# A change to a kernel

A Trainium2 kernel in raw Bass. Each change is traced through the code before it is run; then its result is given, and at the end why.

## The inputs

From the reference program:

~~~python
kernel_name = 'mk_decoder_postln_d1_seqx_r8_d9b96c'
~~~

The reference program's inputs, by name, type and shape:

~~~text
x: float32 [1, 1024, 128]
ctx_1024: float32 [1, 6404, 128]
L0_attn_U: float32 [128, 32]
L0_xattn_Wq: float32 [128, 128]
L0_xattn_bq: float32 [128]
L0_xattn_Wk: float32 [128, 128]
L0_xattn_bk: float32 [128]
L0_xattn_Wv: float32 [128, 128]
L0_xattn_bv: float32 [128]
L0_xattn_Wo: float32 [128, 128]
L0_xattn_bo: float32 [128]
L0_ffn_clip_x: float32 [1]
L0_ffn_clip_down: float32 [1]
L0_ffn_w_gate: float32 [352, 128]
L0_ffn_w_up: float32 [352, 128]
L0_ffn_w_down: float32 [128, 352]
~~~

## The kernel

This version passes the check below. Parts that the changes do not touch are left out, as marked.

~~~python
import math
from contextlib import ExitStack
import concourse.bass as bass
from concourse import mybir
F32 = mybir.dt.float32
BF16 = mybir.dt.bfloat16
I32 = mybir.dt.int32
ALU = mybir.AluOpType
ACT = mybir.ActivationFunctionType
AX = mybir.AxisListType
P = 128
D = 128
R = 32
T = 1024
TQ = T // P
HQ = 512
S = 6404
NT = -(-S // P)
LAST = S - (NT - 1) * P
CT = 3
NC = NT // CT
CK = CT * P
H = 16
DH = D // H
G = 4
NG = H // G
R2 = 2
G2 = G // R2
KR = 59
W2 = P // R2
K_LOAD = 16 * 3 * R2
Q_LOAD = 16 * 4 * R2
BU = 3
KS = 4
BPC = CT * G // BU
NP = 8
VPC = 4
AHEAD = 5
V_AHEAD = 2 * VPC
DVE_ROWS = 5
PHASES = NG * (T // HQ)
LAST_UNITS = (CT - 1) * G + 1
LAST_BPC = LAST_UNITS // BU
BPP = (NC - 1) * BPC + LAST_BPC
BLOCKS = PHASES * BPP
I = 352
IT = -(-I // P)
ISPANS = [(P, 0, 2), (I - 2 * P, 2, 3)]
EPS = 1e-5
QMAX = 127.0
ROUND = 1.5 * 2.0 ** 23
SCORE_LIMIT = 60.0
SCALE = float(DH) ** -0.5
LOG2E = math.log2(math.e)
QSCALE = SCALE * LOG2E
EW = 512
EH = EW // 2
E_BLOCK = BPC - 2
E_UNITS = NC - 2
EXP2_LEAD = 0x3aae0400
EXP2 = [753.2197875976562, 522.0919799804688, 180.93934631347656,
        41.8090705871582, 7.287810325622559]
E_MIN = -116.0
E_STEPS = 12
E_TAKEN = 4
assert NT == NC * CT and 2 * BPC == NP and NC % KS == 1 and NG % KS == 0 and LAST <= P // G
assert LAST_UNITS % BU == 0 and LAST_BPC == 3 and BLOCKS % NP == 0
def decoder_layer(nc, x, ctx_in, U, Wq, bq, Wk, bk, Wv, bv, Wo, bo, clip_x, clip_down,
                  w_gate, w_up, w_down, out, score_limit=SCORE_LIMIT):
    stack = ExitStack()
    with stack:
        def sb(name, shape, dt=F32):
            return stack.enter_context(nc.sbuf_tensor(name, shape, dt))
        def sem(name):
            return stack.enter_context(nc.semaphore(name))
        k_parts_dram = nc.dram_tensor("k_parts_dram", [NC, 3, P, CK], BF16, kind="Internal")
        q_parts_dram = nc.dram_tensor("q_parts_dram", [2, 3, P, HQ], BF16, kind="Internal")
        shift_dram = nc.dram_tensor("shift_dram", [2, NG, 3, G, HQ], BF16, kind="Internal")
        ps = stack.enter_context(nc.psum_tensor("ps", [P, 8, 512], F32))
        ACC = [6, 7]
# ... lines 81 to 122 left out
        bias_turned = sb("bias_turned", [2, D])
        k_parts = sb("k_parts", [P, 4, 3, CK], BF16)
        q_parts = sb("q_parts", [P, 2, 3, HQ], BF16)
        qf = sb("qf", [P, 2, HQ])
        qr = sb("qr", [P, 2, HQ])
        k_abs = sb("k_abs", [P, NC])
        q_abs = sb("q_abs", [P, 2])
        kq_max = sb("kq_max", [P, 3])
# ... lines 131 to 135 left out
        v_op = sb("v_op", [P, 2, CT, G * (DH + 1)])
        probs = sb("probs", [P, NP, BU, 512])
        e_t = sb("e_t", [P, EW])
        e_f = sb("e_f", [P, EW])
        e_u = sb("e_u", [P, EW])
        e_pow = sb("e_pow", [P, EW], I32)
        acc_sb = sb("acc_sb", [P, HQ])
        acc_t = sb("acc_t", [P, HQ // R, R])
        att_rden = sb("att_rden", [P, HQ // R])
        att_rows = sb("att_rows", [P, HQ])
# ... lines 146 to 166 left out
        act_s = sb("act_s", [P, 8])
        gu_s = sb("gu_s", [P, 2, IT])
        xq_t = sb("xq_t", [P, T], BF16)
        probs_flat = probs.rearrange("p n u t -> p (n u t)")
        attn_e = probs_flat[:, (NP * BU * 512 - TQ * T):].rearrange("p (j t) -> p j t", j=TQ)
        kr = probs[:, 0].rearrange("p u t -> p (u t)").rearrange("p (k t) -> p k t", k=4)
        hq = k_parts.rearrange("p a b c -> p (a b c)")[:, 0:IT * T].rearrange("p (i t) -> p i t", i=IT)
# ... lines 174 to 193 left out
        k_loaded = [sem(f"k_loaded{i}") for i in range(KS)]
        q_loaded = [sem("q_loaded0"), sem("q_loaded1")]
        v_staged = sem("v_staged")
        scores_done, probs_ready, values_done = sem("scores_done"), sem("probs_ready"), sem("values_done")
        acc_step, e_step, e_probs = sem("acc_step"), sem("e_step"), sem("e_probs")
        e_pow_ready = sem("e_pow_ready")
        att_ready, o_written = sem("att_ready"), sem("o_written")
        g_k_loaded, g_q_loaded = sem("g_k_loaded"), sem("g_q_loaded")
        g_scores_done, g_max_taken = sem("g_scores_done"), sem("g_max_taken")
# ... lines 203 to 205 left out
        class Chain:
            def __init__(self, engine, semaphore):
                self.engine, self.semaphore, self.count = engine, semaphore, 0
            def step(self, instruction):
                self.count += 1
                instruction.then_inc(self.semaphore, 1)
                self.engine.wait_ge(self.semaphore, self.count)
        x_rows = x.rearrange("a (p j) d -> (a p) j d", j=TQ)
        out_rows = out.rearrange("a (p j) d -> (a p) j d", j=TQ)
        ctx_flat = ctx_in.rearrange("a s d -> (a s) d")
        ctx_rows = ctx_flat[0:(NT - 1) * P, :].rearrange("(p j) d -> p j d", j=NT - 1)
        def row_bc(ap):
            v = ap.rearrange("(a n) -> a n", a=1)
            return bass.AP(v.tensor, v.offset, [[0, P], [1, ap.shape[0]]])
        def e_count(ph, c):
            return ph * E_UNITS + max(c - 1, 0) + 1
        def e_low(ap):
            return ap.bitcast(mybir.dt.int16).rearrange("p (t w) -> p t w", w=2)[:, :, 0]
        block = stack.enter_context(nc.Block())
        def load_k(sp, slot, chunk, group, signal, counter=None, count=None):
            src = k_parts_dram[chunk, 0, group, :]
            rows = P // (NG * R2)
            starts = [[sp.snap(src.offset + n * (P * CK) + r * (rows * CK)) for r in range(R2)]
                      for n in range(3)]
            if counter is not None:
                sp.wait_ge(counter, count)
            for r in range(R2):
                for part, (a, copies) in enumerate(((0, 3), (24, 3), (48, 1))):
                    sp.dma_start(k_op[W2 * r + a:W2 * r + a + DH * copies, slot, :, :
                                      ].rearrange("p i t -> p (i t)"),
                                 bass.AP(src.tensor, starts[part][r],
                                         [[G2 * CK, DH], [0, copies], [1, G2 * CK]])
                                 ).then_inc(signal, 16)
        def load_q(sp, slot, half, group_rows, group, signal, counter=None, count=None):
            src = q_parts_dram[half, 0, group_rows, :]
            rows = P // (NG * R2)
# ... lines 242 to 314 left out
            def load_ctx(c0, k):
                sp.dma_start(ctx_nat[:, k % 4], ctx_rows[:, bass.ds((c0 + k) * CT, CT), :]
                             ).then_inc(ctx_loaded[k % 4], 16)
            def store_k(c0, k):
                sp.wait_ge(k_parts_ready, c0 + (k + 1))
                sp.dma_start(k_parts_dram[c0 + k].rearrange("a p t -> p a t"), k_parts[:, k % 4]
                             ).then_inc(k_parts_written[k % 4], 16)
# ... lines 322 to 374 left out
            def all_written():
                for slot in range(4):
                    sp.wait_ge(k_parts_written[slot], 16 * len(range(slot, NC, 4)))
# ... lines 378 to 389 left out
                def load(slot, before, chunk, group):
                    load_k(sp, slot, chunk, slice(32 * group, 32 * group + 32), k_loaded[slot],
                           scores_done, before + AHEAD)
# ... lines 393 to 413 left out
        def _(pool):
# ... lines 415 to 435 left out
            def third_part(c0, k):
                pool.wait_ge(k_mid_ready, c0 + (k + 1))
                pool.tensor_tensor(k_parts[:, k % 4, 2, :], kr[:, k % 4, :], k_parts[:, k % 4, 1, :],
                                   ALU.subtract).then_inc(k_parts_ready, 1)
# ... lines 440 to 462 left out
            pool.tensor_tensor(
                x1_bo[:], x1[:],
                bass.AP(bo_bc[:].tensor, bo_bc[:].offset, [list(bo_bc[:].ap[0]), [0, TQ], [1, D]]),
                ALU.add).then_inc(x1_bo_ready, 1)
            def stage(slot, m, tile, head):
                pool.wait_ge(v_ready, NC + 1)
                pool.wait_ge(values_done, m * VPC + VPC)
                pool.tensor_copy(
                    v_op[:, slot].rearrange("p j (h d) -> p j h d", h=G),
                    v_all[:, bass.ds(tile, CT), head:head + G, :]).then_inc(v_staged, 1)
            def powers(ph, c):
                pool.wait_ge(e_step, E_STEPS * (e_count(ph, c) - 1) + 2)
                pool.tensor_scalar(e_pow[:], e_low(e_t[:]), float(2 ** 23), float(EXP2_LEAD),
                                   ALU.mult, ALU.add).then_inc(e_pow_ready, 1)
            for ph in range(PHASES):
                for c in range(NC):
                    m = ph * NC + c
                    stage(m % 2, m, c * CT, ph % NG * G)
                    if c != 1 and c < NC - 1:
                        powers(ph, c)
        @block.scalar
        def _(act):
            chain = Chain(act, act_step)
# ... lines 486 to 493 left out
            act.activation(y_sq[:], y_rhs[0:R, :], ACT.Square).then_inc(act_setup, 1)
            def turn_ctx(c0, k, first):
                act.wait_ge(ctx_turned, c0 + (k + 1))
                if not (first and k < 2):
                    act.wait_ge(v_projected, c0 + (k - 1))
                act.activation(ctx_t[:, k % 2, :], ps[:, k % 2, 0:CK], ACT.Copy).then_inc(ctx_t_ready, 1)
            def whole(c0, k, first):
                act.wait_ge(k_projected, c0 + (k + 1))
                if not (first and k < 2):
                    act.wait_ge(k_r_ready, c0 + (k - 1))
                act.activation(kf[:, k % 2, :], ps[:, 2 + k % 2, 0:CK], ACT.Identity,
                               bias=bias_cols[:, 0:1]).then_inc(kf_ready, 1)
            def first_part(c0, k, first):
                if not first:
                    act.wait_ge(k_parts_written[k % 4], c0 * 4 + 16 * (k // 4))
                act.wait_ge(kf_ready, c0 + (k + 1))
                act.activation(k_parts[:, k % 4, 0, :], kf[:, k % 2, :], ACT.Copy
                               ).then_inc(k_hi_ready, 1)
            def second_part(c0, k):
                act.wait_ge(k_r_ready, c0 + (k + 1))
                act.activation(k_parts[:, k % 4, 1, :], kr[:, k % 4, :], ACT.Copy
                               ).then_inc(k_mid_ready, 1)
            def prepare(c0, k, first, fresh):
                if not fresh or k >= 1:
                    if first and k == 1:
                        act.wait_ge(dve_setup, V_BIAS)
                    whole(c0, k - 1, first)
                turn_ctx(c0, k, first)
                if not fresh or k >= 1:
                    first_part(c0, k - 1, first)
                if not fresh or k >= 2:
                    second_part(c0, k - 2)
# ... lines 526 to 549 left out
            for half in range(2):
                act.wait_ge(pe_setup, SETUP_Q + half)
                chain.step(act.activation(qf[:, half, :], ps[:, 6 + half, :], ACT.Identity,
                                          bias=bias_cols[:, 1:2], scale=QSCALE))
                act.activation(q_parts[:, half, 0, :], qf[:, half, :], ACT.Copy).then_inc(act_setup, 1)
            with act.Fori(2, NC // 4) as r:
                for k in range(4):
# ... lines 557 to 563 left out
            act.wait_ge(k_parts_ready, NC)
            def exponentials(b, count, columns=BU * 512):
                act.wait_ge(scores_done, count)
                bank = BU * (b % 2)
                act.activation(probs[:, b % NP].rearrange("p u t -> p (u t)")[:, 0:columns],
                               ps[:, bank:bank + BU, :].rearrange("p u t -> p (u t)")[:, 0:columns],
                               ACT.Exp, scale=1.0 / LOG2E).then_inc(probs_ready, 1)
            def shared(s):
                return BU * 512 - EW if s == E_BLOCK else BU * 512
            for ph in range(PHASES):
                f = ph * BPP
                for s in range(BPC):
                    exponentials(f + s, f + (s + 1 + AHEAD), shared(s))
                for s in range(BPC, 2 * BPC):
                    exponentials(f + s, f + (s + 1 + AHEAD))
                with act.Fori(0, E_UNITS // 2) as r:
                    for s in range(2 * BPC, 4 * BPC):
                        exponentials(f + s, r * (2 * BPC) + (f + s + 1 + AHEAD), shared(s % BPC))
                for s in range((NC - 1) * BPC, BPP):
                    exponentials(f + s, f + (s + 1 + AHEAD))
            act.wait_ge(pe_tail, TAIL_ATT_T)
            act.activation(o_t[32 * (NG - 1):P, HQ:T], ps[32 * (NG - 1):P, 1, :], ACT.Copy
                           ).then_inc(act_tail, 1)
            act.preload_act_table(ACT.Sqrt)
            def norm(signal, target):
                act.wait_ge(dve_tail, signal)
                for j in range(DVE_ROWS, TQ):
                    last = act.activation(target[:, j, :], res[:, j, :], ACT.Identity,
                                          scale=rstd[:, j:j + 1], bias=shift[:, j:j + 1])
                return last
# ... lines 594 to 617 left out
        def spread(dve, js):
            for j in js:
                last = dve.bn_stats(stats[:, j, :], res[:, j, :])
            return last
        def moments(dve):
            for j in range(TQ):
                last = dve.bn_aggr(mean_var[:, j, :], stats[:, j, :])
            return last
        def normalise(dve, target, js):
            for j in js:
                last = dve.tensor_scalar(target[:, j, :], res[:, j, :], mean_var[:, j, 0:1],
                                         rstd[:, j:j + 1], ALU.subtract, ALU.mult)
            return last
        @block.vector
        def _(dve):
# ... lines 633 to 672 left out
            def ffn_weights():
                dve.wait_ge(ffn_w_loaded, FFN_LOADS)
                for rows, a, b in ISPANS:
                    dve.tensor_reduce(w_gu_max[0:rows, :, a:b], w_gu[0:rows, :, a:b, :], AX.X, ALU.max,
                                      apply_absolute_value=True)
                chain.step(dve.tensor_reduce(w_dn_s[:, 0:1], w_dn[:], AX.X, ALU.max,
                                             apply_absolute_value=True))
                for rows, a, b in ISPANS:
                    dve.tensor_scalar(w_gu_scale[0:rows, :, a:b], w_gu_max[0:rows, :, a:b], 1.0 / QMAX,
                                      None, ALU.mult)
                chain.step(dve.tensor_scalar(w_dn_s[:, 1:2], w_dn_s[:, 0:1], 1.0 / QMAX, None, ALU.mult))
                for rows, a, b in ISPANS:
                    dve.reciprocal(w_gu_inv[0:rows, :, a:b], w_gu_scale[0:rows, :, a:b])
                chain.step(dve.reciprocal(w_dn_s[:, 2:3], w_dn_s[:, 1:2]))
                each = [(w_gu[0:rows, n, i, :], w_gu_inv[0:rows, n, i:i + 1], w_gu_q[0:rows, n, i, :])
                        for rows, a, b in ISPANS for i in range(a, b) for n in range(2)]
                each.append((w_dn[:], w_dn_s[:, 2:3], w_dn_q[:]))
                for w, inv, _ in each:
                    last = dve.tensor_scalar(w, w, inv, QMAX, ALU.mult, ALU.min)
                chain.step(last)
                for w, _, _ in each:
                    last = dve.tensor_scalar(w, w, -QMAX - 1.0, ROUND, ALU.max, ALU.add)
                chain.step(last)
                for w, _, q in each:
                    last = dve.tensor_scalar(q, w, ROUND, None, ALU.subtract)
                dve.tensor_scalar(dn_diag[:], ident[:], w_dn_s[:, 1:2], None, ALU.mult)
                chain.step(last)
            ffn_weights()
            chain.step(dve.memset(gmax[:], 0.0))
            dve.wait_ge(attn_e_ready, TQ)
            chain.step(dve.reciprocal(attn_rden[:], attn_den[:]))
            dve.wait_ge(pe_setup, SETUP_OT)
            for j in range(TQ):
# ... lines 706 to 735 left out
            def largest():
                dve.wait_ge(k_abs_ready, NC)
                dve.tensor_reduce(kq_max[:, 0:1], k_abs[:], AX.X, ALU.max)
                chain.step(dve.tensor_reduce(kq_max[:, 1:2], q_abs[:], AX.X, ALU.max))
                dve.tensor_tensor(kq_max[:, 2:3], kq_max[:, 0:1], kq_max[:, 1:2], ALU.mult
                                  ).then_inc(dve_setup, 1)
# ... lines 742 to 753 left out
            dve.tensor_tensor(v_all[:, NT - 1].rearrange("p (g k) d -> p g k d", k=G),
                              v_all[:, NT - 1].rearrange("p (g k) d -> p g k d", k=G),
                              bass.AP(last_rows[:].tensor, last_rows[:].offset,
                                      [list(last_rows[:].ap[0]), [0, NG], [1, G], [0, DH + 1]]),
                              ALU.mult).then_inc(v_ready, 1)
            def add_acc(ph):
                dve.wait_ge(values_done, V_AHEAD + VPC * NC * (ph + 1))
                acc_chain.step(dve.tensor_copy(acc_sb[:], ps[:, ACC[0], :]))
                acc_chain.step(dve.tensor_tensor(acc_sb[:], acc_sb[:], ps[:, ACC[1], :], ALU.add))
            acc_chain = Chain(dve, acc_step)
            halves = (slice(0, EH), slice(EH, EW))
            def take(ph, c):
                block = ph * BPP + c * BPC + E_BLOCK
                bank = BU * (block % 2) + BU - 1
                done = E_STEPS * (e_count(ph, c) - 1)
                dve.wait_ge(scores_done, block + 1 + AHEAD)
                for cols in halves:
                    score = ps[:, bank, 512 - EW + cols.start:512 - EW + cols.stop]
                    dve.tensor_scalar(e_t[:, cols], score, E_MIN, ROUND, ALU.max, ALU.add
                                      ).then_inc(e_step, 1)
                for n, cols in enumerate(halves):
                    score = ps[:, bank, 512 - EW + cols.start:512 - EW + cols.stop]
                    dve.wait_ge(e_step, done + n + 1)
                    dve.scalar_tensor_tensor(out=e_f[:, cols], in0=score, scalar=E_MIN,
                                             in1=e_low(e_t[:, cols]), op0=ALU.max, op1=ALU.subtract
                                             ).then_inc(e_step, 1)
            def power(ph, c):
                block = ph * BPP + c * BPC + E_BLOCK
                done = E_STEPS * (e_count(ph, c) - 1)
                for i, a in enumerate(reversed(EXP2[1:])):
                    u = e_f if i == 0 else e_u
                    for n, cols in enumerate(halves):
                        dve.wait_ge(e_step, done + 2 + 2 * i + n + 1)
                        dve.scalar_tensor_tensor(out=e_u[:, cols], in0=u[:, cols], scalar=a,
                                                 in1=e_f[:, cols], op0=ALU.add, op1=ALU.mult
                                                 ).then_inc(e_step, 1)
                for n, cols in enumerate(halves):
                    dve.wait_ge(e_step, done + E_STEPS - 2 + n + 1)
                    dve.wait_ge(e_pow_ready, e_count(ph, c))
                    dve.scalar_tensor_tensor(
                        out=probs[:, block % NP, BU - 1, 512 - EW + cols.start:512 - EW + cols.stop],
                        in0=e_u[:, cols], scalar=EXP2[0], in1=e_pow[:, cols].bitcast(F32),
                        op0=ALU.add, op1=ALU.mult).then_inc(e_probs, 1)
            def turn_acc():
                acc_chain.step(dve.transpose(acc_t[:].rearrange("p n d -> p (n d)"), acc_sb[:]))
                acc_chain.step(dve.reciprocal(att_rden[:], acc_t[:, :, DH]))
                acc_chain.step(dve.tensor_tensor(
                    acc_t[:, :, 0:DH], acc_t[:, :, 0:DH],
                    bass.AP(att_rden[:].tensor, att_rden[:].offset,
                            [list(att_rden[:].ap[0]), [1, HQ // R], [0, DH]]), ALU.mult))
            for ph in range(PHASES):
                take(ph, 0)
                if ph:
                    add_acc(ph - 1)
                power(ph, 0)
                if ph:
                    turn_acc()
                    if ph > 1:
                        dve.wait_ge(o_written, 16 * G * (ph - 1))
                    dve.transpose(att_rows[:], acc_t[:].rearrange("p n d -> p (n d)")).then_inc(att_ready, 1)
                for c in range(2, NC - 1):
                    take(ph, c)
                    power(ph, c)
            dve.wait_ge(x1_bo_ready, 1)
            for b in range(2):
                dve.wait_ge(pe_tail, TAIL_WO[b])
# ... lines 820 to 846 left out
            def norm(std, target):
                dve.wait_ge(act_tail, std)
                chain.step(dve.reciprocal(rstd[:], rstd[:]))
                dve.scalar_tensor_tensor(out=shift[:], in0=mean_var[:, :, 0], scalar=-1.0, in1=rstd[:],
                                         op0=ALU.mult, op1=ALU.mult).then_inc(dve_tail, 1)
                normalise(dve, target, range(DVE_ROWS)).then_inc(dve_tail, 1)
# ... lines 853 to 855 left out
            def global_scale(column, signal):
                dve.wait_ge(pe_tail, signal)
                dve.tensor_reduce(gmax_row[:, column:column + 1], ps[0:1, 2, 0:P], AX.X, ALU.max
                                  ).then_inc(dve_tail, 1)
                dve.wait_ge(pe_tail, signal + 1)
                chain.step(dve.tensor_scalar(act_s[:, 2 * column:2 * column + 1], ps[:, 2, P:P + 1],
                                             sig[:, column:column + 1], None, ALU.mult))
                dve.reciprocal(act_s[:, 2 * column + 1:2 * column + 2],
                               act_s[:, 2 * column:2 * column + 1]).then_inc(dve_tail, 1)
# ... lines 865 to 917 left out
        def _(pe):
# ... lines 919 to 931 left out
            def turn(c0, k, first):
                pe.wait_ge(ctx_loaded[k % 4], c0 * 4 + 16)
                if not (first and k < 2):
                    pe.wait_ge(ctx_t_ready, c0 + (k - 1))
                for j in range(CT):
                    last = pe.transpose(ps[:, k % 2, P * j:P * j + P], ctx_nat[:, k % 4, j, :], ident[:])
                last.then_inc(ctx_turned, 1)
            def project(c0, k, first):
                pe.wait_ge(ctx_t_ready, c0 + (k + 1))
                if not (first and k < 2):
                    pe.wait_ge(kf_ready, c0 + (k - 1))
                    pe.wait_ge(v_ready, c0 + (k - 1))
                pe.matmul(ps[:, 2 + k % 2, 0:CK], wk_turned[:], ctx_t[:, k % 2, :],
                          start=True, stop=True).then_inc(k_projected, 1)
                for j in range(CT):
                    last = pe.matmul(ps[:, 4 + k % 2, P * j:P * j + P],
                                     ctx_t[:, k % 2, P * j:P * j + P], wv_sb[:], start=True, stop=True)
                last.then_inc(v_projected, 1)
            def prepare(c0, k):
                turn(c0, k, False)
                project(c0, k - 1, False)
# ... lines 953 to 971 left out
            def attend(j):
                pe.wait_ge(attn_e_ready, j + 1)
                for b in range(2):
                    last = pe.matmul(ps[:, 4 + b, :], x_nat[:, j, :], attn_e[:, j, HQ * b:HQ * b + HQ],
                                     start=(j == 0), stop=(j == TQ - 1), skip_group_check=True)
                if j == TQ - 1:
                    last.then_inc(attn_o_done, 1)
# ... lines 979 to 1034 left out
            def score(kslot, q, bank, j, k, a):
                i, r = divmod(k, R2)
                return pe.matmul(ps[a:a + P // G, bank, :],
                                 k_op[W2 * r:W2 * r + KR, kslot, i, P * j + a:P * j + a + P // G],
                                 q_op[W2 * r:W2 * r + KR, q, i, :], start=True, stop=True,
                                 skip_group_check=True)
            def scores(kslot, q, ph, last_chunk, s):
                banks = [BU * ((ph * BPP + s) % 2) + u for u in range(BU)]
                packed = last_chunk and s == LAST_BPC - 1
                if packed:
                    for k in range(0, G, R2):
                        score(kslot, q, banks[BU - 1], CT - 1, k, P // G * k)
                for u in range(BU - packed):
                    j, k = divmod(s * BU + u, G)
                    for a in range(0, P, P // G):
                        last = score(kslot, q, banks[u], j, k, a)
                if packed:
                    for k in range(1, G, R2):
                        last = score(kslot, q, banks[BU - 1], CT - 1, k, P // G * k)
                last.then_inc(scores_done, 1)
            def values(slot, first_block, j, last_chunk, count=1, first=False, a=0, b=HQ):
                packed = last_chunk and j == CT - 1
                for k in range(G):
                    block, u = divmod(j * G + (0 if packed else k), BU)
                    for h in range(R2):
                        if packed and h != k // G2:
                            continue
                        last = pe.matmul(ps[32 * k:32 * k + DH + 1, ACC[h], a:b],
                                         v_op[W2 * h:W2 * h + W2, slot, j, (DH + 1) * k:(DH + 1) * (k + 1)],
                                         probs[W2 * h:W2 * h + W2, (first_block + block) % NP, u, a:b],
                                         start=first, stop=True, skip_group_check=True)
                last.then_inc(values_done, count)
            def chunk(ph, c, i=None, reach=0):
                m = ph * NC + c
                q = ph % 2
                f = ph * BPP + c * BPC
                def at(count, step):
                    return count if i is None else pe.to_reg(i * (reach * step) + count)
                def wait(signal, count):
                    if i is not None:
                        pe.wait_ge(consts_ready, 1)
                    pe.wait_ge(signal, count)
                for s in range(LAST_BPC if c == NC - 1 else BPC):
                    if s == 0 and c:
                        wait(e_step, at(E_STEPS * (e_count(ph, c - 1) - 1) + E_TAKEN,
                                        E_STEPS))
                    wait(probs_ready, at(f + s + 1, BPC))
                    scores(m % KS, q, ph, c == NC - 1, s)
                    if s == 2 and m + 1 < PHASES * NC:
                        wait(k_loaded[(m + 1) % KS], at(K_LOAD * ((m + 1) // KS + 1), K_LOAD // KS))
                    if m == 0:
                        continue
                    slot = 1 - m % 2
                    if s == 0:
                        wait(v_staged, at(m, 1))
                    if c == 0:
                        if s < CT:
                            values(slot, f - LAST_BPC, s, True, count=2 if s == 1 else 1)
                    elif c == NC - 1:
                        if s == 2:
                            pe.wait_ge(e_probs, 2 * e_count(ph, c - 1))
                        values(slot, f - BPC, s, False, count=2 if s == 1 else 1)
                    elif s == 0:
                        if c == 1 and ph:
                            pe.wait_ge(acc_step, ACC_STEPS * (ph - 1) + 2)
                        values(slot, f - BPC, 0, False, first=c == 1)
                    elif s == 3:
                        wait(e_probs, at(2 * e_count(ph, c - 1), 2))
                        values(slot, f - BPC, 2, False)
                    else:
                        values(slot, f - BPC, 1, False, a=(s - 1) * (HQ // 2), b=s * (HQ // 2))
            pe.wait_ge(k_loaded[0], K_LOAD)
            for ph in range(PHASES):
                pe.wait_ge(q_loaded[ph % 2], Q_LOAD * (ph // 2 + 1))
                chunk(ph, 0)
                chunk(ph, 1)
                with pe.Fori(0, (NC - 5) // KS) as i:
                    for c in range(2, 2 + KS):
                        chunk(ph, c, i, KS)
                for c in range(NC - 3, NC):
                    chunk(ph, c)
            def project_out(half):
                for st in range(4):
                    j = 4 * half + st
                    last = pe.matmul(ps[:, WO_BANKS[half], P * st:P * st + P],
                                     o_t[:, P * j:P * j + P], wo_sb[:], start=True, stop=True)
                last.then_inc(pe_tail, 1)
            pe.wait_ge(o_written, 16 * G * NG)
            pe.wait_ge(probs_ready, BLOCKS + 1)
            project_out(0)
            pe.wait_ge(v_staged, PHASES * NC)
            for j in range(CT):
                pe.wait_ge(probs_ready, BLOCKS + min(j + 1, 2))
                values((PHASES * NC - 1) % 2, BLOCKS - LAST_BPC, j, True, count=2 if j == 1 else 1)
            pe.wait_ge(acc_step, LAST_ACC)
            for j in range(4):
                last = pe.transpose(ps[:, 0, P * j:P * j + P], acc_sb[:, P * j:P * j + P], ident[:])
# ... lines 1132 to 1158 left out
            def spread_max(column, at, first):
                pe.wait_ge(dve_tail, at)
                pe.transpose(ps[0:1, 2, 0:P], gmax[:, column:column + 1], ident[:]).then_inc(pe_tail, 1)
                pe.wait_ge(dve_tail, at + 1)
                pe.matmul(ps[:, 2, P:P + 1], ones_row[:], gmax_row[:, first:first + 1], start=True,
                          stop=True).then_inc(pe_tail, 1)
# ... lines 1165 to 1186 left out
W_LOADS = 16 * 6
FFN_LOADS = 16 * 7
SETUP_XT, SETUP_YT, SETUP_BIAS, SETUP_NROW, SETUP_NCOL, SETUP_OT, SETUP_X1T = 1, 2, 3, 4, 5, 6, 7
SETUP_Q = 8
SETUP_BOUND = 10
ACC_STEPS = 5
LAST_ACC = ACC_STEPS * (PHASES - 1) + 2
V_XT, V_Y, V_BIAS, V_YL, V_NROW, V_NORMS, V_RES, V_VAR, V_X1, V_KQ = 1, 2, 3, 4, 5, 6, 7, 8, 9, 10
ACT_SIG, ACT_OT, ACT_STD1, ACT_X1T, ACT_Q = 2, 3, 4, 5, 6
TAIL_WO, TAIL_ACC_T, TAIL_ATT_T = (1, 6), 2, 5
TAIL_DN_BC, TAIL_W_T, TAIL_MAX2, TAIL_GU, TAIL_MAX3, TAIL_DOWN = 3, 4, 7, 9, 15, 17
WO_BANKS = [2, 6]
TAIL_VAR2, TAIL_NORM2, TAIL_X2, TAIL_GM2, TAIL_S2, TAIL_XQ = 4, 7, 8, 9, 11, 12
TAIL_GU_FREE = 12
TAIL_GM3, TAIL_S3, TAIL_HQ, TAIL_VAR3, TAIL_NORM3, TAIL_OUT = 16, 18, 19, 22, 23, 24
ACT_STD2, ACT_X2, ACT_XR, ACT_SILU, ACT_HR, ACT_STD3, ACT_OUT = 2, 3, 4, 5, 8, 10, 11
_INS = ['x', 'ctx_1024', 'L0_attn_U', 'L0_xattn_Wq', 'L0_xattn_bq', 'L0_xattn_Wk', 'L0_xattn_bk',
        'L0_xattn_Wv', 'L0_xattn_bv', 'L0_xattn_Wo', 'L0_xattn_bo', 'L0_ffn_clip_x',
        'L0_ffn_clip_down', 'L0_ffn_w_gate', 'L0_ffn_w_up', 'L0_ffn_w_down']
def kernel(**inputs):
# ... lines 1207 to 1212 left out
    for name in _INS:
        a = _np.ascontiguousarray(inputs[name])
        arrays[f"in_{name}_dram"] = a
        args.append(nc.dram_tensor(f"in_{name}_dram", a.shape, _mybir.dt.from_np(a.dtype),
                                   kind="ExternalInput").ap())
    args.append(nc.dram_tensor("out_0_dram", (1, T, D), F32, kind="ExternalOutput").ap())
# ... lines 1219 to 1222 left out
~~~

## The check

Each version is built for the chip and then run in the instruction-level simulator with its race detector on. The run must end, and the outputs must be finite and agree with the reference within bounds. A version can fail by a data race, a semaphore race, a deadlock, NaN or inf, wrong values, a read of memory that it has not written, or a refusal by the build. The simulator fills memory that was never written with NaN and refuses most reads of bytes that still belong to an earlier tile. The race detector takes semaphore waits and drains, with what follows from them, as order. Queue order serves between TensorE's matmuls and transposes, except in the row-tile case below; on another engine it does not order a compute instruction's write after an earlier compute instruction's read, whatever the distance. It also counts as data races, when nothing orders them, two engines on one PSUM bank and 32-partition quadrant, reads included; two matmuls from different row tiles of one tiling mode into one bank and quadrant; and two Pool instructions in which different Q7 cores both read or both write the same 16 partitions, the cores being counted from each operand's start partition. A wait on an engine's compute instruction covers its earlier compute instructions. Most reads of SBUF or PSUM bytes last written under another tensor's name are refused, padding included.

## Change 1, to the kernel above

~~~diff
--- before.py
+++ after.py
@@ -55,15 +55,20 @@
 QSCALE = SCALE * LOG2E
 EW = 512
 EH = EW // 2
-E_BLOCK = BPC - 2
-E_UNITS = NC - 2
-EXP2_LEAD = 0x3aae0400
-EXP2 = [753.2197875976562, 522.0919799804688, 180.93934631347656,
-        41.8090705871582, 7.287810325622559]
+E_LOOP = 4
+E_TURN = ((0, 2), (1, 1), (2, 0), (2, 3), (3, 2))
+E_FIRST = 2
+E_AT = ([(0, 0)] + [(c + k, t) for c in range(E_FIRST, NC - 3, E_LOOP) for k, t in E_TURN] +
+        [(NC - 3, 2), (NC - 2, 1), (NC - 1, 0)])
+E_UNITS = len(E_AT)
+EXP2_OFF = 2
+EXP2_LEAD = 0x3a8bec00 - EXP2_OFF * 2 ** 23
+EXP2 = [9.525652885437012, 28.199888229370117, 45.54460906982422, 132.23011779785156]
 E_MIN = -116.0
-E_STEPS = 12
-E_TAKEN = 4
+E_STEPS = 4
+E_AHEAD = 2
 assert NT == NC * CT and 2 * BPC == NP and NC % KS == 1 and NG % KS == 0 and LAST <= P // G
+assert E_LOOP == KS and E_FIRST == 2
 assert LAST_UNITS % BU == 0 and LAST_BPC == 3 and BLOCKS % NP == 0
 def decoder_layer(nc, x, ctx_in, U, Wq, bq, Wk, bk, Wv, bv, Wo, bo, clip_x, clip_down,
                   w_gate, w_up, w_down, out, score_limit=SCORE_LIMIT):
@@ -123,8 +128,7 @@
         bias_turned = sb("bias_turned", [2, D])
         k_parts = sb("k_parts", [P, 4, 3, CK], BF16)
         q_parts = sb("q_parts", [P, 2, 3, HQ], BF16)
-        qf = sb("qf", [P, 2, HQ])
-        qr = sb("qr", [P, 2, HQ])
+        q_work = sb("q_work", [P, 4, HQ])
         k_abs = sb("k_abs", [P, NC])
         q_abs = sb("q_abs", [P, 2])
         kq_max = sb("kq_max", [P, 3])
@@ -136,9 +140,9 @@
         v_op = sb("v_op", [P, 2, CT, G * (DH + 1)])
         probs = sb("probs", [P, NP, BU, 512])
         e_t = sb("e_t", [P, EW])
-        e_f = sb("e_f", [P, EW])
-        e_u = sb("e_u", [P, EW])
-        e_pow = sb("e_pow", [P, EW], I32)
+        e_f0 = sb("e_f", [P, EW])
+        e_u0 = sb("e_u", [P, EW])
+        e_pow0 = sb("e_pow", [P, EW], I32)
         acc_sb = sb("acc_sb", [P, HQ])
         acc_t = sb("acc_t", [P, HQ // R, R])
         att_rden = sb("att_rden", [P, HQ // R])
@@ -167,6 +171,10 @@
         act_s = sb("act_s", [P, 8])
         gu_s = sb("gu_s", [P, 2, IT])
         xq_t = sb("xq_t", [P, T], BF16)
+        qf, qr = q_work[:, 0:2, :], q_work[:, 2:4, :]
+        e_f = [e_f0[:], q_work[:, 0, :]]
+        e_u = [e_u0[:], q_work[:, 1, :]]
+        e_pow = [e_pow0[:], q_work[:, 2, :].bitcast(I32)]
         probs_flat = probs.rearrange("p n u t -> p (n u t)")
         attn_e = probs_flat[:, (NP * BU * 512 - TQ * T):].rearrange("p (j t) -> p j t", j=TQ)
         kr = probs[:, 0].rearrange("p u t -> p (u t)").rearrange("p (k t) -> p k t", k=4)
@@ -196,7 +204,8 @@
         v_staged = sem("v_staged")
         scores_done, probs_ready, values_done = sem("scores_done"), sem("probs_ready"), sem("values_done")
         acc_step, e_step, e_probs = sem("acc_step"), sem("e_step"), sem("e_probs")
-        e_pow_ready = sem("e_pow_ready")
+        e_rounded, e_taken = sem("e_rounded"), sem("e_taken")
+        e_pow_ready, e_square_ready = sem("e_pow_ready"), sem("e_square_ready")
         att_ready, o_written = sem("att_ready"), sem("o_written")
         g_k_loaded, g_q_loaded = sem("g_k_loaded"), sem("g_q_loaded")
         g_scores_done, g_max_taken = sem("g_scores_done"), sem("g_max_taken")
@@ -217,8 +226,8 @@
         def row_bc(ap):
             v = ap.rearrange("(a n) -> a n", a=1)
             return bass.AP(v.tensor, v.offset, [[0, P], [1, ap.shape[0]]])
-        def e_count(ph, c):
-            return ph * E_UNITS + max(c - 1, 0) + 1
+        def e_count(ph, c, t):
+            return ph * E_UNITS + sum(at <= (c, t) for at in E_AT)
         def e_low(ap):
             return ap.bitcast(mybir.dt.int16).rearrange("p (t w) -> p t w", w=2)[:, :, 0]
         block = stack.enter_context(nc.Block())
@@ -470,16 +479,25 @@
                 pool.tensor_copy(
                     v_op[:, slot].rearrange("p j (h d) -> p j h d", h=G),
                     v_all[:, bass.ds(tile, CT), head:head + G, :]).then_inc(v_staged, 1)
-            def powers(ph, c):
-                pool.wait_ge(e_step, E_STEPS * (e_count(ph, c) - 1) + 2)
-                pool.tensor_scalar(e_pow[:], e_low(e_t[:]), float(2 ** 23), float(EXP2_LEAD),
+            def powers(ph, c, t):
+                n = e_count(ph, c, t)
+                f, u, pow2 = e_f[n % 2], e_u[n % 2], e_pow[n % 2]
+                if n > 2:
+                    pool.wait_ge(e_probs, E_AHEAD + 2 * (n - 2))
+                pool.wait_ge(e_rounded, 2 * n)
+                pool.tensor_scalar(pow2, e_low(e_t[:]), float(2 ** 23), float(EXP2_LEAD),
                                    ALU.mult, ALU.add).then_inc(e_pow_ready, 1)
+                pool.wait_ge(e_taken, 2 * n)
+                pool.scalar_tensor_tensor(out=u, in0=f, scalar=EXP2[0], in1=f, op0=ALU.add,
+                                          op1=ALU.mult).then_inc(e_square_ready, 1)
             for ph in range(PHASES):
                 for c in range(NC):
                     m = ph * NC + c
-                    stage(m % 2, m, c * CT, ph % NG * G)
-                    if c != 1 and c < NC - 1:
-                        powers(ph, c)
+                    for t in range(BPC):
+                        if t == 2:
+                            stage(m % 2, m, c * CT, ph % NG * G)
+                        if (c, t) in E_AT:
+                            powers(ph, c, t)
         @block.scalar
         def _(act):
             chain = Chain(act, act_step)
@@ -568,19 +586,20 @@
                 act.activation(probs[:, b % NP].rearrange("p u t -> p (u t)")[:, 0:columns],
                                ps[:, bank:bank + BU, :].rearrange("p u t -> p (u t)")[:, 0:columns],
                                ACT.Exp, scale=1.0 / LOG2E).then_inc(probs_ready, 1)
-            def shared(s):
-                return BU * 512 - EW if s == E_BLOCK else BU * 512
+            def chunk(ph, c, i=None):
+                f = ph * BPP + c * BPC
+                for t in range(LAST_BPC if c == NC - 1 else BPC):
+                    count = f + t + 1 + AHEAD
+                    exponentials(f + t, count if i is None else i * (E_LOOP * BPC) + count,
+                                 BU * 512 - EW if (c, t) in E_AT else BU * 512)
             for ph in range(PHASES):
-                f = ph * BPP
-                for s in range(BPC):
-                    exponentials(f + s, f + (s + 1 + AHEAD), shared(s))
-                for s in range(BPC, 2 * BPC):
-                    exponentials(f + s, f + (s + 1 + AHEAD))
-                with act.Fori(0, E_UNITS // 2) as r:
-                    for s in range(2 * BPC, 4 * BPC):
-                        exponentials(f + s, r * (2 * BPC) + (f + s + 1 + AHEAD), shared(s % BPC))
-                for s in range((NC - 1) * BPC, BPP):
-                    exponentials(f + s, f + (s + 1 + AHEAD))
+                for c in range(E_FIRST):
+                    chunk(ph, c)
+                with act.Fori(0, (NC - 3 - E_FIRST) // E_LOOP) as i:
+                    for c in range(E_FIRST, E_FIRST + E_LOOP):
+                        chunk(ph, c, i)
+                for c in range(NC - 3, NC):
+                    chunk(ph, c)
             act.wait_ge(pe_tail, TAIL_ATT_T)
             act.activation(o_t[32 * (NG - 1):P, HQ:T], ps[32 * (NG - 1):P, 1, :], ACT.Copy
                            ).then_inc(act_tail, 1)
@@ -699,6 +718,7 @@
                 chain.step(last)
             ffn_weights()
             chain.step(dve.memset(gmax[:], 0.0))
+            dve.sem_inc(e_probs, E_AHEAD)
             dve.wait_ge(attn_e_ready, TQ)
             chain.step(dve.reciprocal(attn_rden[:], attn_den[:]))
             dve.wait_ge(pe_setup, SETUP_OT)
@@ -762,38 +782,45 @@
                 acc_chain.step(dve.tensor_tensor(acc_sb[:], acc_sb[:], ps[:, ACC[1], :], ALU.add))
             acc_chain = Chain(dve, acc_step)
             halves = (slice(0, EH), slice(EH, EW))
-            def take(ph, c):
-                block = ph * BPP + c * BPC + E_BLOCK
+            def take(ph, c, t):
+                n = e_count(ph, c, t)
+                block = ph * BPP + c * BPC + t
                 bank = BU * (block % 2) + BU - 1
-                done = E_STEPS * (e_count(ph, c) - 1)
+                f = e_f[n % 2]
+                if n > 1:
+                    dve.wait_ge(e_pow_ready, n - 1)
                 dve.wait_ge(scores_done, block + 1 + AHEAD)
                 for cols in halves:
-                    score = ps[:, bank, 512 - EW + cols.start:512 - EW + cols.stop]
-                    dve.tensor_scalar(e_t[:, cols], score, E_MIN, ROUND, ALU.max, ALU.add
-                                      ).then_inc(e_step, 1)
-                for n, cols in enumerate(halves):
-                    score = ps[:, bank, 512 - EW + cols.start:512 - EW + cols.stop]
-                    dve.wait_ge(e_step, done + n + 1)
-                    dve.scalar_tensor_tensor(out=e_f[:, cols], in0=score, scalar=E_MIN,
+                    dve.tensor_scalar(e_t[:, cols], ps[:, bank, cols], E_MIN, ROUND + EXP2_OFF,
+                                      ALU.max, ALU.add).then_inc(e_rounded, 1)
+                for i, cols in enumerate(halves):
+                    dve.wait_ge(e_rounded, 2 * (n - 1) + i + 1)
+                    dve.scalar_tensor_tensor(out=f[:, cols], in0=ps[:, bank, cols], scalar=E_MIN,
                                              in1=e_low(e_t[:, cols]), op0=ALU.max, op1=ALU.subtract
+                                             ).then_inc(e_taken, 1)
+            def cube(ph, c, t):
+                n = e_count(ph, c, t)
+                f, u = e_f[n % 2], e_u[n % 2]
+                dve.wait_ge(e_square_ready, n)
+                for cols in halves:
+                    dve.scalar_tensor_tensor(out=f[:, cols], in0=u[:, cols], scalar=EXP2[2],
+                                             in1=f[:, cols], op0=ALU.add, op1=ALU.mult
                                              ).then_inc(e_step, 1)
-            def power(ph, c):
-                block = ph * BPP + c * BPC + E_BLOCK
-                done = E_STEPS * (e_count(ph, c) - 1)
-                for i, a in enumerate(reversed(EXP2[1:])):
-                    u = e_f if i == 0 else e_u
-                    for n, cols in enumerate(halves):
-                        dve.wait_ge(e_step, done + 2 + 2 * i + n + 1)
-                        dve.scalar_tensor_tensor(out=e_u[:, cols], in0=u[:, cols], scalar=a,
-                                                 in1=e_f[:, cols], op0=ALU.add, op1=ALU.mult
-                                                 ).then_inc(e_step, 1)
-                for n, cols in enumerate(halves):
-                    dve.wait_ge(e_step, done + E_STEPS - 2 + n + 1)
-                    dve.wait_ge(e_pow_ready, e_count(ph, c))
-                    dve.scalar_tensor_tensor(
-                        out=probs[:, block % NP, BU - 1, 512 - EW + cols.start:512 - EW + cols.stop],
-                        in0=e_u[:, cols], scalar=EXP2[0], in1=e_pow[:, cols].bitcast(F32),
-                        op0=ALU.add, op1=ALU.mult).then_inc(e_probs, 1)
+            def power(ph, c, t):
+                n = e_count(ph, c, t)
+                f, u, pow2 = e_f[n % 2], e_u[n % 2], e_pow[n % 2]
+                block = ph * BPP + c * BPC + t
+                done = E_STEPS * (n - 1)
+                for i, cols in enumerate(halves):
+                    dve.wait_ge(e_step, done + i + 1)
+                    dve.scalar_tensor_tensor(out=f[:, cols], in0=f[:, cols], scalar=EXP2[3],
+                                             in1=pow2[:, cols].bitcast(F32), op0=ALU.add, op1=ALU.mult
+                                             ).then_inc(e_step, 1)
+                for i, cols in enumerate(halves):
+                    dve.wait_ge(e_step, done + 2 + i + 1)
+                    dve.scalar_tensor_tensor(out=probs[:, block % NP, BU - 1, cols], in0=u[:, cols],
+                                             scalar=EXP2[1], in1=f[:, cols], op0=ALU.add, op1=ALU.mult
+                                             ).then_inc(e_probs, 1)
             def turn_acc():
                 acc_chain.step(dve.transpose(acc_t[:].rearrange("p n d -> p (n d)"), acc_sb[:]))
                 acc_chain.step(dve.reciprocal(att_rden[:], acc_t[:, :, DH]))
@@ -802,18 +829,23 @@
                     bass.AP(att_rden[:].tensor, att_rden[:].offset,
                             [list(att_rden[:].ap[0]), [1, HQ // R], [0, DH]]), ALU.mult))
             for ph in range(PHASES):
-                take(ph, 0)
-                if ph:
-                    add_acc(ph - 1)
-                power(ph, 0)
-                if ph:
-                    turn_acc()
-                    if ph > 1:
-                        dve.wait_ge(o_written, 16 * G * (ph - 1))
-                    dve.transpose(att_rows[:], acc_t[:].rearrange("p n d -> p (n d)")).then_inc(att_ready, 1)
-                for c in range(2, NC - 1):
-                    take(ph, c)
-                    power(ph, c)
+                for n, at in enumerate(E_AT):
+                    take(ph, *at)
+                    if n > 1:
+                        power(ph, *E_AT[n - 1])
+                    elif n == 0 and ph:
+                        power(ph - 1, *E_AT[-1])
+                    cube(ph, *at)
+                    if n == 0:
+                        power(ph, *at)
+                        if ph:
+                            add_acc(ph - 1)
+                            turn_acc()
+                            if ph > 1:
+                                dve.wait_ge(o_written, 16 * G * (ph - 1))
+                            dve.transpose(att_rows[:], acc_t[:].rearrange("p n d -> p (n d)")
+                                          ).then_inc(att_ready, 1)
+            power(PHASES - 1, *E_AT[-1])
             dve.wait_ge(x1_bo_ready, 1)
             for b in range(2):
                 dve.wait_ge(pe_tail, TAIL_WO[b])
@@ -1064,45 +1096,59 @@
                                          probs[W2 * h:W2 * h + W2, (first_block + block) % NP, u, a:b],
                                          start=first, stop=True, skip_group_check=True)
                 last.then_inc(values_done, count)
-            def chunk(ph, c, i=None, reach=0):
+            def chunk(ph, c, i=None):
                 m = ph * NC + c
                 q = ph % 2
                 f = ph * BPP + c * BPC
                 def at(count, step):
-                    return count if i is None else pe.to_reg(i * (reach * step) + count)
+                    return count if i is None else pe.to_reg(i * step + count)
                 def wait(signal, count):
                     if i is not None:
                         pe.wait_ge(consts_ready, 1)
                     pe.wait_ge(signal, count)
+                def wait_unit(signal, ahead, ph_u, c_u, t):
+                    turn = 0 if i is None else 1
+                    if (c_u + turn * E_LOOP, t) in E_AT:
+                        n = e_count(ph_u, c_u + turn * E_LOOP, t) - turn * len(E_TURN)
+                        wait(signal, at(ahead + 2 * n, 2 * len(E_TURN)))
+                def made(back, j, a=0, b=HQ, count=1, first=False):
+                    ph_v, c_v = (ph, c - back) if c >= back else (ph - 1, c - back + NC)
+                    if ph_v < 0:
+                        return
+                    if j == 0:
+                        wait(v_staged, at(m - back + 1, KS))
+                    if a == 0:
+                        for t in range(BPC):
+                            if (t * BU + BU - 1) // G == j:
+                                wait_unit(e_probs, E_AHEAD, ph_v, c_v, t)
+                    values((m - back) % 2, ph_v * BPP + c_v * BPC, j, c_v == NC - 1, count, first, a, b)
                 for s in range(LAST_BPC if c == NC - 1 else BPC):
-                    if s == 0 and c:
-                        wait(e_step, at(E_STEPS * (e_count(ph, c - 1) - 1) + E_TAKEN,
-                                        E_STEPS))
-                    wait(probs_ready, at(f + s + 1, BPC))
+                    if c or s >= 2:
+                        wait_unit(e_taken, 0, ph, *((c, s - 2) if s >= 2 else (c - 1, s + 2)))
+                    elif ph:
+                        wait_unit(e_taken, 0, ph - 1, NC - 1, s + 1)
+                    wait(probs_ready, at(f + s + 1, KS * BPC))
                     scores(m % KS, q, ph, c == NC - 1, s)
                     if s == 2 and m + 1 < PHASES * NC:
-                        wait(k_loaded[(m + 1) % KS], at(K_LOAD * ((m + 1) // KS + 1), K_LOAD // KS))
-                    if m == 0:
-                        continue
-                    slot = 1 - m % 2
-                    if s == 0:
-                        wait(v_staged, at(m, 1))
+                        wait(k_loaded[(m + 1) % KS], at(K_LOAD * ((m + 1) // KS + 1), K_LOAD))
                     if c == 0:
-                        if s < CT:
-                            values(slot, f - LAST_BPC, s, True, count=2 if s == 1 else 1)
-                    elif c == NC - 1:
-                        if s == 2:
-                            pe.wait_ge(e_probs, 2 * e_count(ph, c - 1))
-                        values(slot, f - BPC, s, False, count=2 if s == 1 else 1)
+                        if s < 2:
+                            made(2, s + 1, count=2 - s)
+                        else:
+                            made(1, s - 2, count=s - 1)
+                    elif c == 1 and s < 2:
+                        if s == 0:
+                            made(2, 2)
                     elif s == 0:
+                        made(2, 1, a=HQ // 2)
+                    elif s == 1:
+                        made(2, 2)
+                    elif s == 2:
                         if c == 1 and ph:
                             pe.wait_ge(acc_step, ACC_STEPS * (ph - 1) + 2)
-                        values(slot, f - BPC, 0, False, first=c == 1)
-                    elif s == 3:
-                        wait(e_probs, at(2 * e_count(ph, c - 1), 2))
-                        values(slot, f - BPC, 2, False)
+                        made(1, 0, first=c == 1)
                     else:
-                        values(slot, f - BPC, 1, False, a=(s - 1) * (HQ // 2), b=s * (HQ // 2))
+                        made(1, 1, b=HQ // 2)
             pe.wait_ge(k_loaded[0], K_LOAD)
             for ph in range(PHASES):
                 pe.wait_ge(q_loaded[ph % 2], Q_LOAD * (ph // 2 + 1))
@@ -1110,7 +1156,7 @@
                 chunk(ph, 1)
                 with pe.Fori(0, (NC - 5) // KS) as i:
                     for c in range(2, 2 + KS):
-                        chunk(ph, c, i, KS)
+                        chunk(ph, c, i)
                 for c in range(NC - 3, NC):
                     chunk(ph, c)
             def project_out(half):
@@ -1119,13 +1165,17 @@
                     last = pe.matmul(ps[:, WO_BANKS[half], P * st:P * st + P],
                                      o_t[:, P * j:P * j + P], wo_sb[:], start=True, stop=True)
                 last.then_inc(pe_tail, 1)
+            last_m = PHASES * NC - 1
+            for j in range(1, CT):
+                values((last_m - 1) % 2, BLOCKS - LAST_BPC - BPC, j, False, count=3 - j)
             pe.wait_ge(o_written, 16 * G * NG)
             pe.wait_ge(probs_ready, BLOCKS + 1)
             project_out(0)
             pe.wait_ge(v_staged, PHASES * NC)
+            pe.wait_ge(e_probs, E_AHEAD + 2 * E_UNITS * PHASES)
             for j in range(CT):
                 pe.wait_ge(probs_ready, BLOCKS + min(j + 1, 2))
-                values((PHASES * NC - 1) % 2, BLOCKS - LAST_BPC, j, True, count=2 if j == 1 else 1)
+                values(last_m % 2, BLOCKS - LAST_BPC, j, True, count=2 if j == 1 else 1)
             pe.wait_ge(acc_step, LAST_ACC)
             for j in range(4):
                 last = pe.transpose(ps[:, 0, P * j:P * j + P], acc_sb[:, P * j:P * j + P], ident[:])
~~~

### Trace

1. Hunks in order.
- Constants: `E_AT` replaces `E_BLOCK`; `E_STEPS` 4, `E_AHEAD` 2, new polynomial.
- Buffers: `q_work` replaces `qf`/`qr`; `e_f`, `e_u`, `e_pow` become pairs, the second halves in `q_work`.
- Semaphores `e_rounded`, `e_taken`, `e_square_ready` are added; `e_count` takes t.
- Pool: `powers` also makes a square; `stage` moves to t == 2.
- ACT: loops by chunk, with a 1024-column block at each unit.
- DVE: `sem_inc(e_probs, 2)`; `take`, `cube`, `power` in a software pipeline.
- PE: `wait_unit`, `made`, values lagging up to two chunks, new tail values.

2. Numbers. NT=51, NC=17, BPC=4, BPP=67, PHASES=8, BLOCKS=536. E_AT = (0,0); for c=2,6,10: (c,2),(c+1,1),(c+2,0),(c+2,3),(c+3,2); then (14,2),(15,1),(16,0). E_UNITS=19. The chunk loops run three turns, (17-5)/4=3 on both PE and ACT.

3. Do the polynomial and exponent agree? Centre f=-2: u = 4-19.05+28.20 = 13.15. Cubic: (13.15-2·0 form) `(u0+45.54)*f + 132.23` with u0=4-19.05=-15.05. This gives 30.49·(-2)+132.23 = 71.25, and u0+28.20=13.15. The product is 936.9, times lead 0x3a8bec00 ≈ 0.001068, about 1.00. `ROUND + EXP2_OFF` shifts t by 2 and the lead takes 2 exponents back. At -116 the exponent field is 115-114=1, still normal. Values close.

4. Are the reused work buffers ordered on DVE? `take` n writes `f` of parity n%2, last read by `power` n-2. The write follows `wait_ge(e_rounded, 2*(n-1)+i+1)`, met by an instruction issued after that power, and a wait covers earlier ones. `e_t` is rewritten after `e_pow_ready` n-1 (Pool's read) and after cube n-1's `e_square_ready`, which follows e_taken 2(n-1) (DVE's own read). `u` and `pow2` on Pool wait `e_probs, 2+2(n-2)`, the last reader being power n-2. Cube's in-place write waits for Pool's square. e_step runs cube 2, power 2 per unit, in unit order, so `done+i+1` and `done+2+i+1` name the right half. Pool's new scalar_tensor_tensor touches SBUF only.

5. `q_work` under unit 1: is setup still reading it? Its setup readers are partly left out, but q_parts come from them and unit 1 follows scores made from those parts. No printed line contradicts that.

6. Are score banks freed? Block f+s overwrites f+s-2. `wait_unit(e_taken, 0, ...)` names (c,s-2), (c-1,s+2), or in phase change (16,s+1). Loop trip i=0, c=2, s=0: (1,2) becomes (5,2), count 6-5=1, wait 2; i=1: 12, the sixth unit, (5,2). Exit c=14, s=0: (13,2), count 16. ACT reads the first two banks and DVE the third. Closed by these counts.

7. Are probs slots freed? Block (c,s) takes the slot of (c-2,s). Chunk c-2's j=1 second half is issued after scores(c,0) and reads blocks 1 and 2; the overwrite needs scores(c,1). j=2 goes after scores(c,1), before scores(c,2). At a phase start, (0,2) takes (15,1), read at c=0,s=0. (1,1) takes (16,0), read at c=0,s=2. Each reader precedes the signal that admits the writer.

8. Values counts. Normal chunk: j=0, half j=1, half j=1, j=2: 4. Chunk 15: 1+2+1; chunk 16: 1+2+1. Stage m waits 4m+4, with 8 ahead, thus chunks through m-2: right for slot m%2. Chunk m-2 ends by chunk m, s=1, and stage m is first needed at m+1, s=2. add_acc(ph-1) needs chunk 16's j=2, issued at c=1,s=0, before PE's acc_step wait at c=1,s=2. No cycle.

9. Is each DVE-made unit waited for before the values read it? Unit in block t is 3t+2, giving j=0,1,2,2 for t=0..3, and `made` waits accordingly when a==0. Liveness: (2,2) is written after take(3,1) and read at c=4,s=1. (4,3) is written after take(5,2) and read at c=6,s=1. (14,2) is written after take(15,1) and read at c=16,s=1. (16,0) of the old phase is written after take(ph,0,0) and read at c=0,s=2. (15,1) is read at c=0,s=0 of the next phase through `made(2, 1, count=2)`, which waits e_probs. All fine inside the phases.

10. The tail has no next phase. It runs `for j in range(1, CT): values((last_m - 1) % 2, BLOCKS - LAST_BPC - BPC, j, False, count=3 - j)`, calling `values` directly, not `made`. For j=1, k=1: `divmod(5, 3)` = (1,2), so it reads `probs[..., (529+1) % 8, 2, 0:512]`, slot 2, third unit. That is unit (15,1) of phase 7, number N-1 with N=152, and its only writer is DVE's `power`, signalled by e_probs 2+2·151=304.

11. Does an earlier PE wait cover it? The last e_probs wait is in chunk 16, s=1, `made(2, 2)` for (14,2): 2+2·150=302. At s=2, `made(1, 0)` checks (15,0), not in E_AT: no wait. The e_taken wait at s=2 for (16,0) is 2·152=304, but DVE issues `take(ph, *at)` for (16,0) before `power(ph, *E_AT[n - 1])` for (15,1), so it covers only the take. probs_ready comes from ACT, whose block (15,1) wrote 1024 columns, not the third unit. v_staged for chunk 15 passes through Pool, whose latest e_probs wait by then is older; even powers(16,0) waits only 2+2·150. k_loaded is not waited at s=2 of the last m. Thus nothing orders the DVE write of power(15,1) with this TensorE read.

12. Later waits: `e_probs, E_AHEAD + 2 * E_UNITS * PHASES` = 306 stands after `project_out(0)`, behind the offending values. It protects only chunk 16.

13. Weighing. Every phase-internal access traced closed, and no deadlock was found. The tail read of the (15,1) probabilities is unordered on every schedule. If it ran early it would also use the old contents of slot 2. The ordering fault is met first, as a data race between DVE's write to `probs` and the PE matmul read.

Verdict before the run: it fails with a data race (chance of passing: 4 in 100).

### Result

The version was refused by the build.

~~~text
ValueError: I-2069: Engine Pool is invalid for TensorScalarPtr instruction. Must be DVE. A scalar_tensor_tensor runs only on the Vector engine (DVE), and the compiler refuses the program. Use nc.vector.scalar_tensor_tensor
  line 1269, in kernel: decoder_layer(nc, *args)
  line 422, in decoder_layer: @block.gpsimd
  line 500, in _: powers(ph, c, t)
  line 491, in powers: pool.scalar_tensor_tensor(out=u, in0=f, scalar=EXP2[0], in1=f, op0=ALU.add,
~~~

## Trying a fix

The message says Pool cannot run a `scalar_tensor_tensor`; only the Vector engine can. Change 1 brought it in with `pool.scalar_tensor_tensor(out=u, in0=f, scalar=EXP2[0], in1=f, ...)` in `powers`, so the build stopped before the race found in step 11 could show. It is the only such printed Pool call. The repair must still make `(f + EXP2[0]) * f` on Pool. A `tensor_scalar` and a `tensor_tensor` do this, but the second reads the first's `u`, so a wait must stand between them. `e_square_ready` then rises twice per unit: Pool waits for 2n-1, and `cube` must wait for 2n. Moving the square to DVE would drop part of the intended split. Step 11's tail also needs `e_probs` at 304 before its direct `values` calls.

~~~diff
--- before.py
+++ after.py
@@ -489,6 +489,7 @@
                                    ALU.mult, ALU.add).then_inc(e_pow_ready, 1)
                 pool.wait_ge(e_taken, 2 * n)
-                pool.scalar_tensor_tensor(out=u, in0=f, scalar=EXP2[0], in1=f, op0=ALU.add,
-                                          op1=ALU.mult).then_inc(e_square_ready, 1)
+                pool.tensor_scalar(u, f, EXP2[0], None, ALU.add).then_inc(e_square_ready, 1)
+                pool.wait_ge(e_square_ready, 2 * n - 1)
+                pool.tensor_tensor(u, u, f, ALU.mult).then_inc(e_square_ready, 1)
             for ph in range(PHASES):
                 for c in range(NC):
@@ -802,5 +803,5 @@
                 n = e_count(ph, c, t)
                 f, u = e_f[n % 2], e_u[n % 2]
-                dve.wait_ge(e_square_ready, n)
+                dve.wait_ge(e_square_ready, 2 * n)
                 for cols in halves:
                     dve.scalar_tensor_tensor(out=f[:, cols], in0=u[:, cols], scalar=EXP2[2],
@@ -1167,4 +1168,5 @@
                 last.then_inc(pe_tail, 1)
             last_m = PHASES * NC - 1
+            pe.wait_ge(e_probs, E_AHEAD + 2 * (E_UNITS * PHASES - 1))
             for j in range(1, CT):
                 values((last_m - 1) % 2, BLOCKS - LAST_BPC - BPC, j, False, count=3 - j)
~~~

Pool already runs both replacement instructions, and the two waits order the product after the sum and `cube` after the product. The last `e_square_ready` count is 304, matched by 2n. The tail wait of 304 is met by `power` of (15,1), which needs only `take` of (16,0), whose scores are already issued, so no cycle arises. What remains is risk from faults the refusal hid: the reuse of `q_work` against left-out setup lines, `sem_inc`, and the accuracy of the shorter polynomial. Chance of passing: 77 in 100.

The patched version passed the check.

The run confirms that the patched version builds and passes; it was not run on a chip. The patch cures the refusal and keeps the square on Pool, at the cost of a second Pool instruction and a wait. No run tested the tail wait alone. The forecast's "which needs only `take` of (16,0)" is false: `power` of (15,1) also needs `cube` of (15,1), and so Pool's square.

## Why change 1 failed

The rule that decides comes from the message; what counts is the pairing of engine and instruction, so no semaphore count, loop trip or schedule matters. The first call to `powers`, for unit (0, 0), already builds the instruction. Before the change `powers` held a single `tensor_scalar`, and the printed `scalar_tensor_tensor` calls all stood on `dve`.

The added tail wait plays no part in the message; it concerns the separate ordering fault of steps 10 to 12.

On a chip. The build refuses this version, so no program exists and nothing reaches a chip.

The trace in hindsight. Step 4 stopped short of the fault. It says "Pool's new scalar_tensor_tensor touches SBUF only", which tests the operands' memory and leaves untested whether Pool can issue that instruction. In the printed code every other `scalar_tensor_tensor` is called on `dve`, while printed Pool compute calls are `tensor_tensor`, `tensor_scalar` and `tensor_copy`. That contrast could raise the question, though only the rule in the message settles it.

Step 13 ranked the race as met first, but a refusal by the build precedes any run. Step 3's "(13.15-2·0 form)" is meaningless, though its values 71.25 and 13.15 recount from its rounded coefficients.

The race in steps 10 to 12 holds on the printed lines, but no run showed it. The patched version closes it on those lines: its added wait is 2 + 2·(19·8 − 1) = 304, exactly the finish of unit 151, which is (15, 1) of the last phase, and it stands before the tail's first `values` call.

To carry over. When a change gives an engine a kind of instruction it did not issue before, check that the engine accepts that instruction as well as its operands' memory, before tracing semaphores. In this case moving a `scalar_tensor_tensor` to Pool was refused by the build.
